# A change to a kernel

A Trainium2 kernel in Tile for eight cores. Each change is traced through the code before it is run; then its result is given, and at the end why.

## The inputs

From the reference program:

~~~python
kernel_name = 'mk_adaln_d1_jaxref_r4_ba4b26'
~~~

The reference program's inputs, by name, type and shape, before any split over the cores:

~~~text
L0_attn_inputs: bfloat16 [8, 1024, 256]
L0_attn_w_in: bfloat16 [768, 256]
L0_attn_w_out: bfloat16 [256, 256]
L0_attn_b_out: bfloat16 [256]
L0_ffn_W_r: bfloat16 [256, 256]
L0_ffn_W_k: bfloat16 [256, 256]
L0_ffn_W_v: bfloat16 [256, 256]
L0_ffn_mu_r: bfloat16 [256]
L0_ffn_mu_k: bfloat16 [256]
L0_c: bfloat16 [8, 256]
L0_wmod: bfloat16 [256, 1536]
~~~

## The kernel

This version passes the check below.

~~~python
import concourse.bass as bass
import concourse.tile as tile
from concourse import mybir
from concourse.libnrt import ArmIdentity, get_dma_mask_from_physical, logical_to_physical_core_id
BF = mybir.dt.bfloat16
F32 = mybir.dt.float32
ALU = mybir.AluOpType
ACT = mybir.ActivationFunctionType
AX = ("core_a", "core_b", "hbm")
NB = 8
H, HD = 16, 16
EPS = 1e-5
def input_shard_spec():
    return {"L0_attn_inputs": (AX, None, None), "L0_c": (AX, None)}
def _target(arm):
    base = arm.logical - arm.logical % 8
    phys = logical_to_physical_core_id(base)
    return phys, ArmIdentity(phys, n=128).pa
def kernel(tc, ins, outs):
    nc = tc.nc
    x_d, w_in_d, w_out_d, b_out_d = (ins[k] for k in ("L0_attn_inputs", "L0_attn_w_in", "L0_attn_w_out", "L0_attn_b_out"))
    wr_d, wk_d, wv_d = ins["L0_ffn_W_r"], ins["L0_ffn_W_k"], ins["L0_ffn_W_v"]
    mur_d, muk_d, c_d, wmod_d = ins["L0_ffn_mu_r"], ins["L0_ffn_mu_k"], ins["L0_c"], ins["L0_wmod"]
    out_d = outs[0]
    RING = 2
    LAG = 4
    import contextlib
    with contextlib.ExitStack() as st:
        cst = st.enter_context(tc.sbuf_pool(name="cst", bufs=1))
        wk = st.enter_context(tc.sbuf_pool(name="wk", bufs=8))
        pp = st.enter_context(tc.sbuf_pool(name="pp", bufs=LAG + 3))
        ps_s = st.enter_context(tc.psum_pool(name="ps_s", bufs=RING))
        ps_a = st.enter_context(tc.psum_pool(name="ps_a", bufs=1))
        ps_m = st.enter_context(tc.psum_pool(name="ps_m", bufs=7 - 2 * RING))
        st.enter_context(tc.manual_schedule())
        xs = cst.tile([128, NB, 256], BF, name="xs")
        xv = x_d[0, :, :].rearrange("(b p) d -> p b d", p=128)
        win = cst.tile([128, 6, 256], BF, name="win")
        wiv = w_in_d[:, :].rearrange("(k p) d -> p k d", p=128)
        wmod = cst.tile([128, 2, 1536], BF, name="wmod")
        wmv = wmod_d[:, :].rearrange("(k p) e -> p k e", p=128)
        ccol = cst.tile([128, 2], BF, name="ccol")
        bcol = cst.tile([128, 2], BF, name="bcol")
        mur = cst.tile([128, 2], BF, name="mur")
        muk = cst.tile([128, 2], BF, name="muk")
        wout = cst.tile([128, 2, 256], BF, name="wout")
        wr = cst.tile([128, 2, 256], BF, name="wr")
        wkk = cst.tile([128, 2, 256], BF, name="wkk")
        wv = cst.tile([128, 2, 256], BF, name="wv")
        nc.sync.dma_start(out=xs[:, 0:2, :], in_=xv[:, 0:2, :])
        nc.scalar.dma_start(out=ccol[:], in_=c_d[0, :].rearrange("(k p) -> p k", p=128))
        nc.sync.dma_start(out=win[:, 0:4, :], in_=wiv[:, 0:4, :])
        nc.sync.dma_start(out=wmod[:, :, 0:512], in_=wmv[:, :, 0:512])
        nc.sync.dma_start(out=win[:, 4:6, :], in_=wiv[:, 4:6, :])
        nc.sync.dma_start(out=xs[:, 2:4, :], in_=xv[:, 2:4, :])
        nc.sync.dma_start(out=wmod[:, :, 512:1536], in_=wmv[:, :, 512:1536])
        for t, d in ((bcol, b_out_d), (mur, mur_d), (muk, muk_d)):
            nc.sync.dma_start(out=t[:], in_=d[:].rearrange("(k p) -> p k", p=128))
        for t, d in ((wout, w_out_d), (wr, wr_d), (wkk, wk_d), (wv, wv_d)):
            nc.sync.dma_start(out=t[:], in_=d[:, :].rearrange("(k p) d -> p k d", p=128))
        nc.sync.dma_start(out=xs[:, 4:8, :], in_=xv[:, 4:8, :])
        onesb = cst.tile([128, 512], BF, name="onesb")
        nc.vector.memset(onesb[:], 1.0)
        ident = cst.tile([128, 128], BF, name="ident")
        nc.gpsimd.affine_select(out=ident[:], in_=onesb[:, 0:128], compare_op=ALU.is_equal, fill=0.0, base=0,
                                pattern=[[-1, 128]], channel_multiplier=1)
        neghalf = cst.tile([128, 4], F32, name="neghalf")
        nc.gpsimd.memset(neghalf[:], -0.5)
        hm4 = cst.tile([128, 4, 2], F32, name="hm4")
        nc.gpsimd.memset(hm4[:], 0.25)
        nc.gpsimd.affine_select(out=hm4[:], in_=hm4[:], compare_op=ALU.is_ge, fill=0.0, base=0,
                                pattern=[[-16, 4], [-64, 2]], channel_multiplier=1)
        nc.gpsimd.affine_select(out=hm4[:], in_=hm4[:], compare_op=ALU.is_ge, fill=0.0, base=15,
                                pattern=[[16, 4], [64, 2]], channel_multiplier=-1)
        hm = cst.tile([128, 4], F32, name="hm")
        nc.vector.tensor_reduce(out=hm[:], in_=hm4[:], op=ALU.max, axis=mybir.AxisListType.X)
        KT = cst.tile([128, 2, 1024], BF, name="KT")
        QM = cst.tile([128, NB, 2, 4, 128], BF, name="QM")
        V = cst.tile([128, NB, H, HD + 1], BF, name="V")
        h2T = cst.tile([128, 2, 1026], BF, name="h2T")
        xb = cst.tile([128, NB, 256], BF, name="xb")
        y = cst.tile([128, NB, 256], BF, name="y")
        rec = cst.tile([128, NB, H], F32, name="rec")
        recv = cst.tile([128, 8, NB, 256], BF, name="recv")
        wu = ps_s.tile([128, 512], F32, name="wu", tag="S")
        for _ in range(6):
            nc.tensor.matmul(wu[:], lhsT=onesb[:, 0:128], rhs=onesb[:], start=True, stop=True)
        sil = cst.tile([128, 2, 2], BF, name="sil")
        def mod_cols(lo, hi):
            pm = ps_m.tile([128, hi - lo], F32, name="pmod", tag="m")
            for m in range(lo, hi):
                for k in range(2):
                    for s in range(2):
                        nc.tensor.matmul(pm[:, m - lo:m - lo + 1], lhsT=wmod[:, k, m * 128:(m + 1) * 128],
                                         rhs=sil[:, k, s:s + 1], start=(k + s == 0), stop=(k + s == 2))
            return pm
        modT = cst.tile([128, 12], F32, name="modT")
        winT = cst.tile([128, 2, 768], BF, name="winT")
        def ln_stats(src, name):
            st6 = wk.tile([128, 6], F32, name=name + "st", tag=name + "st")
            nc.vector.bn_stats(out=st6[:], in_=src)
            mv = wk.tile([128, 2], F32, name=name + "mv", tag=name + "mv")
            nc.vector.bn_aggr(out=mv[:], in_=st6[:])
            ve = wk.tile([128, 1], F32, name=name + "ve", tag=name + "ve")
            nc.vector.tensor_scalar(out=ve[:], in0=mv[:, 1:2], scalar1=EPS, scalar2=None, op0=ALU.add)
            rs = wk.tile([128, 1], F32, name=name + "rs", tag=name + "rs")
            nc.gpsimd.tensor_tensor(out=rs[:], in0=ve[:], in1=neghalf[:, 0:1], op=ALU.pow)
            return mv[:, 0:1], rs[:]
        mv1 = cst.tile([128, NB, 2], F32, name="mv1")
        ve1 = cst.tile([128, NB], F32, name="ve1")
        rs1 = cst.tile([128, NB], F32, name="rs1")
        def ln1_moments(i):
            st6 = wk.tile([128, 6], F32, name="l1st", tag="l1st")
            nc.vector.bn_stats(out=st6[:], in_=xs[:, i, :])
            nc.vector.bn_aggr(out=mv1[:, i, :], in_=st6[:])
        def ln1_rstd(lo, hi):
            nc.vector.tensor_scalar(out=ve1[:, lo:hi], in0=mv1[:, lo:hi, 1], scalar1=EPS, scalar2=None, op0=ALU.add)
            nc.gpsimd.tensor_tensor(out=rs1[:, lo:hi], in0=ve1[:, lo:hi], in1=neghalf[:, 0:hi - lo], op=ALU.pow)
        def ln_apply(src, mv, rs, name):
            xn = wk.tile([128, 256], BF, name=name + "xn", tag=name + "xn")
            nc.vector.tensor_scalar(out=xn[:], in0=src, scalar1=mv, scalar2=rs, op0=ALU.subtract, op1=ALU.mult)
            return xn
        def to_T(xn, dst, sc, bi, name, act=False):
            pt = ps_m.tile([128, 2, 128], BF, name=name, tag="m")
            for k in range(2):
                nc.tensor.transpose(pt[:, k, :], xn[:, k * 128:(k + 1) * 128], ident[:])
            for k in range(2):
                if act and k == 0:
                    nc.scalar.activation(out=dst(k), in_=pt[:, k, :], func=ACT.Identity, scale=sc[:, k:k + 1], bias=bi[:, k:k + 1])
                else:
                    nc.vector.tensor_scalar(out=dst(k), in0=pt[:, k, :], scalar1=sc[:, k:k + 1], scalar2=bi[:, k:k + 1],
                                            op0=ALU.mult, op1=ALU.add)
        def prep(i, early=False):
            xn = ln_apply(xs[:, i, :], mv1[:, i, 0:1], rs1[:, i:i + 1], "l1")
            yield
            hT = wk.tile([128, 2, 128], BF, name="hT", tag="hT")
            to_T(xn, lambda k: hT[:, k, :], modT[:, 2:4], modT[:, 0:2], "phT", act=early)
            yield
            pk = ps_m.tile([128, 2, 2, 128], F32, name="pqk", tag="m")
            for s in range(2):
                for g in range(2):
                    for k in range(2):
                        nc.tensor.matmul(pk[:, s, g, :], lhsT=winT[:, k, s * 256 + g * 128:s * 256 + (g + 1) * 128], rhs=hT[:, k, :],
                                         start=(k == 0), stop=(k == 1))
            qT = wk.tile([128, 2, 128], BF, name="qT", tag="qT")
            nc.vector.tensor_copy(out=qT[:], in_=pk[:, 0, :, :])
            if early:
                nc.scalar.activation(out=KT[:, :, i * 128:(i + 1) * 128], in_=pk[:, 1, :, :], func=ACT.Copy)
            else:
                nc.vector.tensor_copy(out=KT[:, :, i * 128:(i + 1) * 128], in_=pk[:, 1, :, :])
            for e in range(4):
                nc.vector.tensor_scalar(out=QM[:, i, :, e, :], in0=qT[:], scalar1=hm[:, e:e + 1], scalar2=None, op0=ALU.mult)
            yield
            pv = ps_m.tile([128, 256], F32, name="pv", tag="m")
            for k in range(2):
                nc.tensor.matmul(pv[:], lhsT=hT[:, k, :], rhs=winT[:, k, 512:768], start=(k == 0), stop=(k == 1))
            nc.vector.tensor_copy(out=V[:, i, :, 0:HD], in_=pv[:].rearrange("p (h d) -> p h d", h=H))
            yield
        def ln1_late():
            for i in range(4, NB):
                ln1_moments(i)
                if i % 2:
                    yield
            ln1_rstd(4, NB)
            yield
        W = {}
        gates = cst.tile([128, 4], F32, name="gates")
        mus = cst.tile([128, 8], F32, name="mus")
        bbc = cst.tile([128, 256], BF, name="bbc")
        def weights2():
            pm = mod_cols(4, 12)
            nc.vector.tensor_copy(out=modT[:, 4:12], in_=pm[:])
            yield
            nc.vector.tensor_scalar(out=modT[:, 8:10], in0=modT[:, 8:10], scalar1=1.0, scalar2=None, op0=ALU.add)
            sgs, abs_ = [], []
            for o, m, f in ((0, 4, 1.0), (2, 10, 0.5)):
                sg = cst.tile([128, 2], F32, name=f"sg{o}")
                nc.vector.tensor_scalar(out=sg[:], in0=modT[:, m:m + 2], scalar1=0.0, scalar2=2.0 * f, op0=ALU.is_ge, op1=ALU.mult)
                ab = cst.tile([128, 2], F32, name=f"ab{o}")
                nc.vector.tensor_scalar(out=ab[:], in0=modT[:, m:m + 2], scalar1=-1.0, scalar2=0.25, op0=ALU.mult, op1=ALU.max)
                sgs.append(sg), abs_.append(ab)
            for o, m, f in ((0, 4, 1.0), (2, 10, 0.5)):
                nc.vector.tensor_tensor(out=abs_[o // 2][:], in0=modT[:, m:m + 2], in1=abs_[o // 2][:], op=ALU.max)
            for o, m in ((0, mur), (4, muk)):
                nc.vector.tensor_copy(out=mus[:, o:o + 2], in_=m[:])
                nc.vector.tensor_scalar(out=mus[:, o + 2:o + 4], in0=m[:], scalar1=-1.0, scalar2=1.0, op0=ALU.mult, op1=ALU.add)
            for o, m, f in ((0, 4, 1.0), (2, 10, 0.5)):
                nc.vector.scalar_tensor_tensor(out=gates[:, o:o + 2], in0=sgs[o // 2][:], scalar=-f, in1=abs_[o // 2][:], op0=ALU.add, op1=ALU.mult)
            yield
            bg = cst.tile([128, 2], F32, name="bg")
            nc.vector.tensor_tensor(out=bg[:], in0=bcol[:], in1=gates[:, 0:2], op=ALU.mult)
            bls = []
            for k in range(2):
                bl = cst.tile([128, 128], BF, name=f"bl{k}")
                nc.vector.tensor_scalar(out=bl[:], in0=onesb[:, 0:128], scalar1=bg[:, k:k + 1], scalar2=None, op0=ALU.mult)
                bls.append(bl)
            yield
            pb = ps_m.tile([128, 256], F32, name="pb", tag="m")
            for k in range(2):
                nc.tensor.matmul(pb[:, k * 128:(k + 1) * 128], lhsT=bls[k][:], rhs=ident[:], start=True, stop=True)
            nc.vector.tensor_copy(out=bbc[:], in_=pb[:])
            yield
            def tr(src, name):
                pt = ps_m.tile([128, 2, 256], BF, name=name, tag="m")
                for k in range(2):
                    for e in range(2):
                        nc.tensor.transpose(pt[:, k, e * 128:(e + 1) * 128], src[:, e, k * 128:(k + 1) * 128], ident[:])
                return pt
            for src, o, name in ((wout, 0, "woT"), (wv, 2, "wvT")):
                g = cst.tile([128, 2, 256], BF, name=name + "g")
                for e in range(2):
                    nc.vector.tensor_scalar(out=g[:, e, :], in0=src[:, e, :], scalar1=gates[:, o + e:o + e + 1], scalar2=None, op0=ALU.mult)
                yield
                pt = tr(g, name + "p")
                t = cst.tile([128, 2, 256], BF, name=name)
                nc.vector.tensor_copy(out=t[:], in_=pt[:])
                W[name] = t
                yield
            for src, o, name in ((wkk, 4, "wkT"), (wr, 0, "wrT")):
                pt = tr(src, name + "p")
                W[name] = [cst.tile([128, 2, 256], BF, name=f"{name}{s}") for s in range(2)]
                for s in range(2):
                    for k in range(2):
                        nc.vector.tensor_scalar(out=W[name][s][:, k, :], in0=pt[:, k, :], scalar1=mus[:, o + 2 * s + k:o + 2 * s + k + 1], scalar2=None, op0=ALU.mult)
                yield
        A = {}
        def normalise(i, acc):
            nc.vector.reciprocal(out=rec[:, i, :], in_=acc[:, :, HD])
            A[i] = cst.tile([128, H, HD], BF, name=f"A{i}")
            nc.vector.tensor_tensor(out=A[i][:], in0=acc[:, :, 0:HD], in1=rec[:, i, :].unsqueeze(2).to_broadcast([128, H, HD]), op=ALU.mult)
        def post(i, tail=False):
            pt = ps_m.tile([128, 2, 128], BF, name="paT", tag="m")
            Af = A[i][:].rearrange("p h d -> p (h d)")
            for k in range(2):
                nc.tensor.transpose(pt[:, k, :], Af[:, k * 128:(k + 1) * 128], ident[:])
            aT = wk.tile([128, 2, 128], BF, name="aT", tag="aT")
            nc.vector.tensor_copy(out=aT[:], in_=pt[:])
            nc.gpsimd.tensor_tensor(out=xb[:, i, :], in0=xs[:, i, :], in1=bbc[:], op=ALU.add)
            yield
            po = ps_m.tile([128, 256], F32, name="po", tag="m")
            for k in range(2):
                nc.tensor.matmul(po[:], lhsT=aT[:, k, :], rhs=W["woT"][:, k, :], start=(k == 0), stop=(k == 1))
            x1 = wk.tile([128, 256], BF, name="x1", tag="x1")
            nc.vector.tensor_tensor(out=x1[:], in0=po[:], in1=xb[:, i, :], op=ALU.add)
            stats = ln_stats(x1[:], "l2")
            yield 3
            xn = ln_apply(x1[:], *stats, "l2")
            yield
            o = 2 + i * 128
            to_T(xn, lambda k: h2T[:, k, o:o + 128], modT[:, 8:10], modT[:, 6:8], "ph2T", act=tail)
            yield
            pk = ps_m.tile([128, 2, 128], F32, name="pfk", tag="m")
            for d in range(2):
                n = 0
                for s in range(2):
                    for k in range(2):
                        nc.tensor.matmul(pk[:, d, :], lhsT=W["wkT"][s][:, k, d * 128:(d + 1) * 128], rhs=h2T[:, k, o - s:o - s + 128], start=(n == 0), stop=(n == 3))
                        n += 1
            kr = wk.tile([128, 2, 128], BF, name="kr", tag="kr")
            nc.vector.tensor_scalar(out=kr[:], in0=pk[:], scalar1=0.0, scalar2=None, op0=ALU.max)
            k2 = wk.tile([128, 2, 128], BF, name="k2", tag="k2")
            nc.vector.tensor_tensor(out=k2[:], in0=kr[:], in1=kr[:], op=ALU.mult)
            yield
            pr = ps_m.tile([128, 256], F32, name="pfr", tag="m")
            n = 0
            for s in range(2):
                for k in range(2):
                    nc.tensor.matmul(pr[:], lhsT=h2T[:, k, o - s:o - s + 128], rhs=W["wrT"][s][:, k, :], start=(n == 0), stop=(n == 3))
                    n += 1
            t = wk.tile([128, 256], BF, name="t", tag="t")
            nc.scalar.activation(out=t[:], in_=pr[:], func=ACT.Tanh, scale=0.5)
            yield
            pv = ps_m.tile([128, 256], F32, name="pfv", tag="m")
            for d in range(2):
                nc.tensor.matmul(pv[:], lhsT=k2[:, d, :], rhs=W["wvT"][:, d, :], start=(d == 0), stop=(d == 1))
            u = wk.tile([128, 256], BF, name="u", tag="u")
            nc.vector.scalar_tensor_tensor(out=u[:], in0=t[:], scalar=1.0, in1=pv[:], op0=ALU.add, op1=ALU.mult)
            nc.vector.tensor_tensor(out=y[:, i, :], in0=x1[:], in1=u[:], op=ALU.add)
            yield
        ov = out_d[:, :, :].rearrange("r (b p) d -> p r b d", p=128)
        with tc.collective(replica_groups=[list(range(8))], shared_outs=[recv[:]], sems=NB) as cc:
            def send(i):
                for arm in tc.SwitchCoreId([mybir.EngineType.Pool, mybir.EngineType.SP], n=128):
                    phys, pa = _target(arm)
                    r = arm.logical % 8
                    if r:
                        cc.remote_dma(recv[:, r, i, :], y[:, i, :], remote_sem=cc.sems[i], pid=pa.pnc, routing_id=pa.rid,
                                      dma_engine_mask=get_dma_mask_from_physical(int(arm), phys))
                    else:
                        if i == 0:
                            cc.wait_entry_barrier(synchronizes=[recv[:]])
                        tot = 0
                        for q in range(int(arm) // 8 * 8, int(arm) // 8 * 8 + 8):
                            if q != int(arm):
                                tot += bin(get_dma_mask_from_physical(q, int(arm))).count("1")
                        cc.wait_inc(cc.sems[i], tot, acquire=[recv[:, 1:8, i, :]])
                        nc.sync.dma_start(out=ov[:, 0, i, :], in_=y[:, i, :])
                        nc.sync.dma_start(out=ov[:, 1:8, i, :], in_=recv[:, 1:8, i, :])
            units = [(i, j, g) for i in range(NB) for j in [i] + list(range(i)) for g in range(2)]
            N = len(units)
            first_of = {i: min(n for n, x in enumerate(units) if x[0] == i) for i in range(NB)}
            last_of = {i: max(n for n, x in enumerate(units) if x[0] == i) for i in range(NB)}
            acc = {}
            pend = {}
            def scores(n):
                i, j, g = units[n]
                S = ps_s.tile([128, 2, 4, 128], F32, name="S", tag="S")
                for t in range(2):
                    b = 64 * t
                    nc.tensor.matmul(S[:, t], lhsT=KT[b:b + 64, g, j * 128:(j + 1) * 128], rhs=QM[b:b + 64, i, g],
                                     start=True, stop=True, tile_position=(b, 0))
                P = pp.tile([128, 8, 128], BF, name="P", tag="P")
                nc.scalar.activation(out=P[:], in_=S[:].rearrange("p t e q -> p (t e) q"), func=ACT.Exp)
                if j == i:
                    nc.gpsimd.affine_select(out=P[:], in_=P[:], compare_op=ALU.is_ge, fill=0.0, base=0,
                                            pattern=[[0, 8], [1, 128]], channel_multiplier=-1)
                pend[n] = P
            def values(n):
                i, j, g = units[n]
                P = pend.pop(n)
                if n == first_of[i]:
                    acc[i] = ps_a.tile([128, H, HD + 1], F32, name="acc", tag="acc")
                for e in range(8):
                    h = g * 8 + e
                    nc.tensor.matmul(acc[i][:, h, :], lhsT=P[:, e, :], rhs=V[:, j, h, :],
                                     start=(n == first_of[i] and e == 0), stop=(n == last_of[i] and e == 7), skip_group_check=True)
                if n == last_of[i]:
                    normalise(i, acc.pop(i))
            ln1_moments(0)
            th = cst.tile([128, 2], F32, name="th")
            nc.scalar.activation(out=th[:], in_=ccol[:], func=ACT.Tanh, scale=0.5)
            ch = cst.tile([128, 2], F32, name="ch")
            nc.vector.tensor_scalar(out=ch[:], in0=ccol[:], scalar1=0.5, scalar2=None, op0=ALU.mult)
            silf = cst.tile([128, 2], F32, name="silf")
            nc.vector.scalar_tensor_tensor(out=silf[:], in0=th[:], scalar=1.0, in1=ch[:], op0=ALU.add, op1=ALU.mult)
            nc.vector.tensor_copy(out=sil[:, :, 0], in_=silf[:])
            nc.vector.tensor_tensor(out=sil[:, :, 1], in0=silf[:], in1=sil[:, :, 0], op=ALU.subtract)
            ln1_moments(1)
            ln1_rstd(0, 2)
            nc.gpsimd.memset(V[:, :, :, HD:HD + 1], 1.0)
            nc.gpsimd.memset(h2T[:, :, 0:2], 0.0)
            pT = ps_s.tile([128, 4, 256], BF, name="pwT", tag="S")
            for e in range(4):
                for k in range(2):
                    nc.tensor.transpose(pT[:, e, k * 128:(k + 1) * 128], win[:, e, k * 128:(k + 1) * 128], ident[:])
            nc.scalar.activation(out=winT[:, :, 0:256].rearrange("p k (e f) -> p e k f", e=2),
                                 in_=pT[:, 0:2, :].rearrange("p e (k f) -> p e k f", k=2), func=ACT.Copy)
            xns = prep(0, True), prep(1, True)
            for x in xns:
                next(x)
            nc.vector.tensor_copy(out=winT[:, :, 256:512].rearrange("p k (e f) -> p e k f", e=2),
                                  in_=pT[:, 2:4, :].rearrange("p e (k f) -> p e k f", k=2))
            pm = mod_cols(0, 4)
            nc.vector.tensor_copy(out=modT[:, 0:2], in_=pm[:, 0:2])
            nc.vector.tensor_scalar(out=modT[:, 2:4], in0=pm[:, 2:4], scalar1=1.0, scalar2=None, op0=ALU.add)
            next(xns[0])
            next(xns[1])
            next(xns[0])
            pT2 = ps_s.tile([128, 2, 256], BF, name="pwT2", tag="S")
            for e in range(2):
                for k in range(2):
                    nc.tensor.transpose(pT2[:, e, k * 128:(k + 1) * 128], win[:, 4 + e, k * 128:(k + 1) * 128], ident[:])
            nc.scalar.activation(out=winT[:, :, 512:768].rearrange("p k (e f) -> p e k f", e=2),
                                 in_=pT2[:].rearrange("p e (k f) -> p e k f", k=2), func=ACT.Copy)
            scores(0)
            scores(1)
            next(xns[1])
            ln1_moments(2)
            ln1_moments(3)
            ln1_rstd(2, 4)
            for x in xns:
                for _ in x:
                    pass
            class Side:
                def __init__(self, name, gen, at):
                    self.name, self.gen, self.at = name, gen, at
            side = []
            done = set()
            sends = []
            def advance(x, now, gap):
                try:
                    w = next(x.gen)
                    x.at = now + max(gap, w or 0) if gap > 1 else now + 1
                except StopIteration:
                    side.remove(x)
                    done.add(x.name)
                    if x.name[0] == "o":
                        sends.append((now + 3, int(x.name[1:])))
            def step(now, rate, gap=2):
                ran = 0
                for x in list(side):
                    if ran < rate and x.at <= now and (x.name[0] != "o" or "w" in done):
                        advance(x, now, gap)
                        ran += 1
            def flush_sends(now):
                for x in list(sends):
                    if x[0] <= now:
                        send(x[1])
                        sends.remove(x)
            done |= {"p0", "p1"}
            for name, gen, at in (("p2", prep(2), 2), ("p3", prep(3), 3), ("l", ln1_late(), 6), ("w", weights2(), 5),
                                  ("p4", prep(4), 12), ("p5", prep(5), 18), ("p6", prep(6), 28), ("p7", prep(7), 42)):
                side.append(Side(name, gen, at))
            n = 2
            while n < N + LAG:
                if n < N:
                    i = units[n][0]
                    while i and f"p{i}" not in done:
                        advance([x for x in side if x.name == f"p{i}"][0], n, 1)
                    scores(n)
                if n >= LAG:
                    m = n - LAG
                    values(m)
                    if m == last_of[units[m][0]]:
                        side.append(Side(f"o{units[m][0]}", post(units[m][0], units[m][0] == NB - 1), n + 1))
                step(n, 2, 1 if n < 8 or n > 58 else 2)
                flush_sends(n)
                n += 1
            while side or sends:
                step(n, 3, 1)
                flush_sends(n)
                n += 1
~~~

## The check

Each version is built for the chip and then run in the instruction-level simulator with its race detector on. The run must end, and the outputs must be finite and agree with the reference within bounds. A version can fail by a data race, a semaphore race, a deadlock, NaN or inf, wrong values, a read of memory that it has not written, or a refusal by the build. The simulator fills memory that was never written with NaN and refuses most reads of bytes that still belong to an earlier tile. Tile gives a tile its slot at its first write; tiles of one tag take their slots in the order in which the code first writes them, while other ready work may be reordered; a deadlock over slots is found when the kernel is built.

## Change 1, to the kernel above

~~~diff
--- before.py
+++ after.py
@@ -23,6 +23,8 @@
     mur_d, muk_d, c_d, wmod_d = ins["L0_ffn_mu_r"], ins["L0_ffn_mu_k"], ins["L0_c"], ins["L0_wmod"]
     out_d = outs[0]
     RING = 2
+    DVE_RATE, PE_RATE = 0.9, 0.32
+    ACCS = 1
     LAG = 4
     import contextlib
     with contextlib.ExitStack() as st:
@@ -30,8 +32,8 @@
         wk = st.enter_context(tc.sbuf_pool(name="wk", bufs=8))
         pp = st.enter_context(tc.sbuf_pool(name="pp", bufs=LAG + 3))
         ps_s = st.enter_context(tc.psum_pool(name="ps_s", bufs=RING))
-        ps_a = st.enter_context(tc.psum_pool(name="ps_a", bufs=1))
-        ps_m = st.enter_context(tc.psum_pool(name="ps_m", bufs=7 - 2 * RING))
+        ps_a = st.enter_context(tc.psum_pool(name="ps_a", bufs=ACCS))
+        ps_m = st.enter_context(tc.psum_pool(name="ps_m", bufs=8 - ACCS - 2 * RING))
         st.enter_context(tc.manual_schedule())
         xs = cst.tile([128, NB, 256], BF, name="xs")
         xv = x_d[0, :, :].rearrange("(b p) d -> p b d", p=128)
@@ -74,6 +76,7 @@
                                 pattern=[[16, 4], [64, 2]], channel_multiplier=-1)
         hm = cst.tile([128, 4], F32, name="hm")
         nc.vector.tensor_reduce(out=hm[:], in_=hm4[:], op=ALU.max, axis=mybir.AxisListType.X)
+        hm3 = cst.tile([128, 2, 128], BF, name="hm3")
         KT = cst.tile([128, 2, 1024], BF, name="KT")
         QM = cst.tile([128, NB, 2, 4, 128], BF, name="QM")
         V = cst.tile([128, NB, H, HD + 1], BF, name="V")
@@ -132,10 +135,10 @@
                                             op0=ALU.mult, op1=ALU.add)
         def prep(i, early=False):
             xn = ln_apply(xs[:, i, :], mv1[:, i, 0:1], rs1[:, i:i + 1], "l1")
-            yield
+            yield 1, 0.5, 0.13
             hT = wk.tile([128, 2, 128], BF, name="hT", tag="hT")
             to_T(xn, lambda k: hT[:, k, :], modT[:, 2:4], modT[:, 0:2], "phT", act=early)
-            yield
+            yield 1, 0.66, 0.53
             pk = ps_m.tile([128, 2, 2, 128], F32, name="pqk", tag="m")
             for s in range(2):
                 for g in range(2):
@@ -148,21 +151,20 @@
                 nc.scalar.activation(out=KT[:, :, i * 128:(i + 1) * 128], in_=pk[:, 1, :, :], func=ACT.Copy)
             else:
                 nc.vector.tensor_copy(out=KT[:, :, i * 128:(i + 1) * 128], in_=pk[:, 1, :, :])
-            for e in range(4):
+                nc.gpsimd.tensor_tensor(out=QM[:, i, :, 3, :], in0=qT[:], in1=hm3[:], op=ALU.mult)
+                yield 1, 0.6, 0
+            for e in range(4 if early else 3):
                 nc.vector.tensor_scalar(out=QM[:, i, :, e, :], in0=qT[:], scalar1=hm[:, e:e + 1], scalar2=None, op0=ALU.mult)
-            yield
+            yield 1, 0.33, 0.26
             pv = ps_m.tile([128, 256], F32, name="pv", tag="m")
             for k in range(2):
                 nc.tensor.matmul(pv[:], lhsT=hT[:, k, :], rhs=winT[:, k, 512:768], start=(k == 0), stop=(k == 1))
             nc.vector.tensor_copy(out=V[:, i, :, 0:HD], in_=pv[:].rearrange("p (h d) -> p h d", h=H))
-            yield
         def ln1_late():
             for i in range(4, NB):
                 ln1_moments(i)
-                if i % 2:
-                    yield
+                yield 1, 0.45, 0
             ln1_rstd(4, NB)
-            yield
         W = {}
         gates = cst.tile([128, 4], F32, name="gates")
         mus = cst.tile([128, 8], F32, name="mus")
@@ -170,7 +172,7 @@
         def weights2():
             pm = mod_cols(4, 12)
             nc.vector.tensor_copy(out=modT[:, 4:12], in_=pm[:])
-            yield
+            yield 2, 0.85, 0
             nc.vector.tensor_scalar(out=modT[:, 8:10], in0=modT[:, 8:10], scalar1=1.0, scalar2=None, op0=ALU.add)
             sgs, abs_ = [], []
             for o, m, f in ((0, 4, 1.0), (2, 10, 0.5)):
@@ -186,7 +188,7 @@
                 nc.vector.tensor_scalar(out=mus[:, o + 2:o + 4], in0=m[:], scalar1=-1.0, scalar2=1.0, op0=ALU.mult, op1=ALU.add)
             for o, m, f in ((0, 4, 1.0), (2, 10, 0.5)):
                 nc.vector.scalar_tensor_tensor(out=gates[:, o:o + 2], in0=sgs[o // 2][:], scalar=-f, in1=abs_[o // 2][:], op0=ALU.add, op1=ALU.mult)
-            yield
+            yield 1, 0.45, 0
             bg = cst.tile([128, 2], F32, name="bg")
             nc.vector.tensor_tensor(out=bg[:], in0=bcol[:], in1=gates[:, 0:2], op=ALU.mult)
             bls = []
@@ -194,12 +196,12 @@
                 bl = cst.tile([128, 128], BF, name=f"bl{k}")
                 nc.vector.tensor_scalar(out=bl[:], in0=onesb[:, 0:128], scalar1=bg[:, k:k + 1], scalar2=None, op0=ALU.mult)
                 bls.append(bl)
-            yield
+            yield 2, 0.33, 0.13
             pb = ps_m.tile([128, 256], F32, name="pb", tag="m")
             for k in range(2):
                 nc.tensor.matmul(pb[:, k * 128:(k + 1) * 128], lhsT=bls[k][:], rhs=ident[:], start=True, stop=True)
             nc.vector.tensor_copy(out=bbc[:], in_=pb[:])
-            yield
+            yield 1, 0.4, 0
             def tr(src, name):
                 pt = ps_m.tile([128, 2, 256], BF, name=name, tag="m")
                 for k in range(2):
@@ -210,19 +212,19 @@
                 g = cst.tile([128, 2, 256], BF, name=name + "g")
                 for e in range(2):
                     nc.vector.tensor_scalar(out=g[:, e, :], in0=src[:, e, :], scalar1=gates[:, o + e:o + e + 1], scalar2=None, op0=ALU.mult)
-                yield
+                yield 1, 0.33, 0.26
                 pt = tr(g, name + "p")
                 t = cst.tile([128, 2, 256], BF, name=name)
                 nc.vector.tensor_copy(out=t[:], in_=pt[:])
                 W[name] = t
-                yield
+                yield 1, 0.4, 0
             for src, o, name in ((wkk, 4, "wkT"), (wr, 0, "wrT")):
                 pt = tr(src, name + "p")
                 W[name] = [cst.tile([128, 2, 256], BF, name=f"{name}{s}") for s in range(2)]
                 for s in range(2):
                     for k in range(2):
                         nc.vector.tensor_scalar(out=W[name][s][:, k, :], in0=pt[:, k, :], scalar1=mus[:, o + 2 * s + k:o + 2 * s + k + 1], scalar2=None, op0=ALU.mult)
-                yield
+                yield 1, 1.03, 0.26
         A = {}
         def normalise(i, acc):
             nc.vector.reciprocal(out=rec[:, i, :], in_=acc[:, :, HD])
@@ -236,19 +238,21 @@
             aT = wk.tile([128, 2, 128], BF, name="aT", tag="aT")
             nc.vector.tensor_copy(out=aT[:], in_=pt[:])
             nc.gpsimd.tensor_tensor(out=xb[:, i, :], in0=xs[:, i, :], in1=bbc[:], op=ALU.add)
-            yield
+            yield 1, 0.34, 0.26
             po = ps_m.tile([128, 256], F32, name="po", tag="m")
             for k in range(2):
                 nc.tensor.matmul(po[:], lhsT=aT[:, k, :], rhs=W["woT"][:, k, :], start=(k == 0), stop=(k == 1))
             x1 = wk.tile([128, 256], BF, name="x1", tag="x1")
             nc.vector.tensor_tensor(out=x1[:], in0=po[:], in1=xb[:, i, :], op=ALU.add)
+            if not tail:
+                yield 1, 0.5, 0
             stats = ln_stats(x1[:], "l2")
-            yield 3
+            yield 2, 0.26, 0
             xn = ln_apply(x1[:], *stats, "l2")
-            yield
+            yield 1, 0.5, 0.13
             o = 2 + i * 128
             to_T(xn, lambda k: h2T[:, k, o:o + 128], modT[:, 8:10], modT[:, 6:8], "ph2T", act=tail)
-            yield
+            yield 1, 0.33, 0.53
             pk = ps_m.tile([128, 2, 128], F32, name="pfk", tag="m")
             for d in range(2):
                 n = 0
@@ -259,8 +263,8 @@
             kr = wk.tile([128, 2, 128], BF, name="kr", tag="kr")
             nc.vector.tensor_scalar(out=kr[:], in0=pk[:], scalar1=0.0, scalar2=None, op0=ALU.max)
             k2 = wk.tile([128, 2, 128], BF, name="k2", tag="k2")
-            nc.vector.tensor_tensor(out=k2[:], in0=kr[:], in1=kr[:], op=ALU.mult)
-            yield
+            (nc.vector if tail else nc.gpsimd).tensor_tensor(out=k2[:], in0=kr[:], in1=kr[:], op=ALU.mult)
+            yield 1, 0, 0.53
             pr = ps_m.tile([128, 256], F32, name="pfr", tag="m")
             n = 0
             for s in range(2):
@@ -269,14 +273,13 @@
                     n += 1
             t = wk.tile([128, 256], BF, name="t", tag="t")
             nc.scalar.activation(out=t[:], in_=pr[:], func=ACT.Tanh, scale=0.5)
-            yield
+            yield 1, 0.34, 0.26
             pv = ps_m.tile([128, 256], F32, name="pfv", tag="m")
             for d in range(2):
                 nc.tensor.matmul(pv[:], lhsT=k2[:, d, :], rhs=W["wvT"][:, d, :], start=(d == 0), stop=(d == 1))
             u = wk.tile([128, 256], BF, name="u", tag="u")
             nc.vector.scalar_tensor_tensor(out=u[:], in0=t[:], scalar=1.0, in1=pv[:], op0=ALU.add, op1=ALU.mult)
-            nc.vector.tensor_tensor(out=y[:, i, :], in0=x1[:], in1=u[:], op=ALU.add)
-            yield
+            (nc.vector if tail else nc.gpsimd).tensor_tensor(out=y[:, i, :], in0=x1[:], in1=u[:], op=ALU.add)
         ov = out_d[:, :, :].rearrange("r (b p) d -> p r b d", p=128)
         with tc.collective(replica_groups=[list(range(8))], shared_outs=[recv[:]], sems=NB) as cc:
             def send(i):
@@ -327,6 +330,7 @@
                 if n == last_of[i]:
                     normalise(i, acc.pop(i))
             ln1_moments(0)
+            ln1_rstd(0, 1)
             th = cst.tile([128, 2], F32, name="th")
             nc.scalar.activation(out=th[:], in_=ccol[:], func=ACT.Tanh, scale=0.5)
             ch = cst.tile([128, 2], F32, name="ch")
@@ -336,9 +340,10 @@
             nc.vector.tensor_copy(out=sil[:, :, 0], in_=silf[:])
             nc.vector.tensor_tensor(out=sil[:, :, 1], in0=silf[:], in1=sil[:, :, 0], op=ALU.subtract)
             ln1_moments(1)
-            ln1_rstd(0, 2)
+            ln1_rstd(1, 2)
             nc.gpsimd.memset(V[:, :, :, HD:HD + 1], 1.0)
             nc.gpsimd.memset(h2T[:, :, 0:2], 0.0)
+            nc.vector.tensor_copy(out=hm3[:].rearrange("p k q -> p (k q)"), in_=hm[:, 3:4].to_broadcast([128, 256]))
             pT = ps_s.tile([128, 4, 256], BF, name="pwT", tag="S")
             for e in range(4):
                 for k in range(2):
@@ -346,8 +351,7 @@
             nc.scalar.activation(out=winT[:, :, 0:256].rearrange("p k (e f) -> p e k f", e=2),
                                  in_=pT[:, 0:2, :].rearrange("p e (k f) -> p e k f", k=2), func=ACT.Copy)
             xns = prep(0, True), prep(1, True)
-            for x in xns:
-                next(x)
+            next(xns[0])
             nc.vector.tensor_copy(out=winT[:, :, 256:512].rearrange("p k (e f) -> p e k f", e=2),
                                   in_=pT[:, 2:4, :].rearrange("p e (k f) -> p e k f", k=2))
             pm = mod_cols(0, 4)
@@ -356,15 +360,16 @@
             next(xns[0])
             next(xns[1])
             next(xns[0])
-            pT2 = ps_s.tile([128, 2, 256], BF, name="pwT2", tag="S")
+            next(xns[1])
+            scores(0)
+            next(xns[1])
+            scores(1)
+            pT2 = ps_m.tile([128, 2, 256], BF, name="pwT2", tag="m")
             for e in range(2):
                 for k in range(2):
                     nc.tensor.transpose(pT2[:, e, k * 128:(k + 1) * 128], win[:, 4 + e, k * 128:(k + 1) * 128], ident[:])
-            nc.scalar.activation(out=winT[:, :, 512:768].rearrange("p k (e f) -> p e k f", e=2),
-                                 in_=pT2[:].rearrange("p e (k f) -> p e k f", k=2), func=ACT.Copy)
-            scores(0)
-            scores(1)
-            next(xns[1])
+            nc.vector.tensor_copy(out=winT[:, :, 512:768].rearrange("p k (e f) -> p e k f", e=2),
+                                  in_=pT2[:].rearrange("p e (k f) -> p e k f", k=2))
             ln1_moments(2)
             ln1_moments(3)
             ln1_rstd(2, 4)
@@ -372,51 +377,55 @@
                 for _ in x:
                     pass
             class Side:
-                def __init__(self, name, gen, at):
-                    self.name, self.gen, self.at = name, gen, at
+                def __init__(self, name, gen, at, dve=0.3, pe=0.0):
+                    self.name, self.gen, self.at, self.dve, self.pe = name, gen, at, dve, pe
             side = []
-            done = set()
+            done = {"p0", "p1"}
             sends = []
-            def advance(x, now, gap):
+            credit = [0.0, 0.0]
+            def advance(x, now):
+                credit[0] -= x.dve
+                credit[1] -= x.pe
                 try:
-                    w = next(x.gen)
-                    x.at = now + max(gap, w or 0) if gap > 1 else now + 1
+                    w, x.dve, x.pe = next(x.gen)
+                    x.at = now + w
                 except StopIteration:
                     side.remove(x)
                     done.add(x.name)
                     if x.name[0] == "o":
                         sends.append((now + 3, int(x.name[1:])))
-            def step(now, rate, gap=2):
-                ran = 0
+            def step(now):
                 for x in list(side):
-                    if ran < rate and x.at <= now and (x.name[0] != "o" or "w" in done):
-                        advance(x, now, gap)
-                        ran += 1
+                    if x.at <= now and (x.name[0] != "o" or "w" in done) and credit[0] > 0 and (x.pe == 0 or credit[1] > 0):
+                        advance(x, now)
             def flush_sends(now):
                 for x in list(sends):
                     if x[0] <= now:
                         send(x[1])
                         sends.remove(x)
-            done |= {"p0", "p1"}
-            for name, gen, at in (("p2", prep(2), 2), ("p3", prep(3), 3), ("l", ln1_late(), 6), ("w", weights2(), 5),
+            for name, gen, at in (("p2", prep(2), 2), ("p3", prep(3), 3), ("w", weights2(), 6), ("l", ln1_late(), 6),
                                   ("p4", prep(4), 12), ("p5", prep(5), 18), ("p6", prep(6), 28), ("p7", prep(7), 42)):
                 side.append(Side(name, gen, at))
             n = 2
             while n < N + LAG:
+                credit[0] = min(credit[0] + DVE_RATE, 1.2)
+                credit[1] = min(credit[1] + PE_RATE, 0.6)
                 if n < N:
                     i = units[n][0]
                     while i and f"p{i}" not in done:
-                        advance([x for x in side if x.name == f"p{i}"][0], n, 1)
+                        advance([x for x in side if x.name == f"p{i}"][0], n)
                     scores(n)
                 if n >= LAG:
                     m = n - LAG
                     values(m)
                     if m == last_of[units[m][0]]:
-                        side.append(Side(f"o{units[m][0]}", post(units[m][0], units[m][0] == NB - 1), n + 1))
-                step(n, 2, 1 if n < 8 or n > 58 else 2)
+                        credit[0] -= 0.5
+                        side.append(Side(f"o{units[m][0]}", post(units[m][0], units[m][0] == NB - 1), n + 1, 0.2, 0.13))
+                step(n)
                 flush_sends(n)
                 n += 1
             while side or sends:
-                step(n, 3, 1)
+                credit[:] = 9.0, 9.0
+                step(n)
                 flush_sends(n)
                 n += 1
~~~

### Trace

1. The hunks in order.
 - Constants `DVE_RATE`, `PE_RATE` and `ACCS = 1` are added, and the PSUM pools are written with `ACCS`.
 - `hm3` [128, 2, 128] bf16 is new in `cst`.
 - `prep` yields tuples (wait, dve, pe); its late form moves head 3 of `QM` to GpSimd and adds a yield.
 - `ln1_late` yields after every moment, and `ln1_rstd(4, NB)` is its last statement with no yield after it.
 - `weights2` yields tuples. `post` yields tuples, loses its closing yield and, when not tail, gains one after `x1` and moves `k2` and `y` to GpSimd.
 - The prologue splits `ln1_rstd`, fills `hm3`, reorders `next(xns[..])`, and moves `pT2` from tag "S" to tag "m" with a VectorE copy.
 - `Side`, `advance` and `step` use credits instead of a rate; "w" is listed before "l".

2. PSUM. `S` is 2*4*128*4 = 4096 bytes, 2 banks, times 2 bufs = 4. `acc` is 16*17*4 = 1088 bytes, 1 bank. `ps_m` is 8 - 1 - 4 = 3 banks, the former count. `pT2` is 2*256*2 = 1024 bytes, inside one "m" slot. Total 8 banks.

3. `hm3` takes 512 bytes per partition. Its writer is `nc.vector.tensor_copy(out=hm3[:]..., in_=hm[:, 3:4].to_broadcast([128, 256]))` in the prologue, after the `tensor_reduce` that fills `hm`. The first reader is the GpSimd multiply in `prep(2)`, later in the code. Writer precedes reader.

4. GpSimd operands. `QM[:, i, :, 3, :]`, `qT` and `hm3`; `kr` and `k2`; `x1`, `u` and `y`: all are SBUF tiles. The Trainium skill's PSUM page bars GpSimd from PSUM, and no operand here is in PSUM. `pk` and `pv` are still read by VectorE. Legal.

5. Is the early `prep` order right? The yields come after the apply, after `to_T`, and after `QM`. The calls are x0 apply; `winT` 256:512; `modT` 0:4; x0 `to_T`; x1 apply; x0 `QM`; x1 `to_T`; `scores(0)`, which needs only block 0; x1 `QM`; `scores(1)`; `pT2` to `winT` 512:768; then both `pv`. `rs1` 0:1 and 1:2 are written earlier by `ln1_rstd(0, 1)` and `ln1_rstd(1, 2)`. Each read has a prior writer. The "S" sequence is wu, pT, S0, S1, with pT read out before S1.

6. Does every generator yield a triple for `w, x.dve, x.pe = next(x.gen)`? All yields of `prep`, `ln1_late`, `weights2` and `post` are replaced in the diff, so unpacking succeeds.

7. Does emission order still put `ln1_rstd(4, NB)` before `prep(4)` reads `rs1[:, 4:5]`? `prep`'s first stage is `ln_apply(xs[:, i, :], mv1[:, i, 0:1], rs1[:, i:i + 1], "l1")`. No `done` test guards "p4"; only `at` = 12 and credit do. "l" needs five advances: four moments, then rstd. The credits must be run by hand. The pair is (dve, pe), refilled by 0.9 and 0.32 and capped at 1.2 and 0.6.
 - n=2: (0.9, 0.32). p2 at 0.3 leaves 0.6.
 - n=3: (1.2, 0.6). p2 (0.5, 0.13), p3 0.3: (0.4, 0.47).
 - n=4: (1.2, 0.6). p2 (0.66, 0.53), p3 (0.5, 0.13): (0.04, -0.06).
 - n=5: (0.94, 0.26). Block 0 ends, minus 0.5; p2 0.6: (-0.16, 0.26).
 - n=6: (0.74, 0.58). Forced p2 (0.33, 0.26) ends; p3 (0.66, 0.53): (-0.25, -0.21).
 - n=7: (0.65, 0.11). p3 0.6; w 0.3: -0.25, w at 9.
 - n=8: (0.65, 0.43). p3 (0.33, 0.26) ends; l 0.3 emits moments 4: (0.02, 0.17).

8. Continued.
 - n=9: 0.92, block 1 ends, minus 0.5 gives 0.42; w 0.85: -0.43.
 - n=10: 0.47; w 0.45 leaves 0.02 with w at 12; l 0.45 emits moments 5: -0.43.
 - n=11: 0.47; l emits moments 6: 0.02.
 - n=12: 0.92. p3 is done, so nothing is forced, and block 2 ends only at n = 11 + 4 = 15, so nothing is debited. w 0.33 leaves 0.59. l 0.45 emits moments 7 and leaves 0.14; l.at becomes 13. Next in the list is p4, with `at` 12 <= 12, pe 0 and credit 0.14 > 0: it advances.

 So p4's `ln_apply` on `xs[:, 4, :]` is emitted at n=12, while `ln1_rstd(4, NB)` cannot be emitted before n=13.

9. Could another line have written `rs1[:, 4:5]`? Its writers are `ln1_rstd(0, 1)`, `(1, 2)`, `(2, 4)` and `(4, NB)`, so columns 4 to 7 have no writer before this read. `rs1` is its own `cst` tile with one buffer. Tile derives dependencies from code order, so the later GpSimd `pow` becomes a write after this read and is made to wait for it. The scalar operand of the VectorE `tensor_scalar` therefore comes from bytes never written. `mv1[:, 4, 0:1]` was written at n=8, so only the scale is missing.

10. Did the old order close this? There "l" began by n=6 and did two moments per trip, while p4 began at 12. The extra yields and the shared credit, with "w" now listed before "l" and spending that credit first, remove that margin.

11. The remaining places, briefly. Posts wait for "w" in `done`. Each `wk` tag sees at most 8 allocations against 8 bufs, so the longer life of `x1` costs no slot. `y` on GpSimd is ordered before `remote_dma` by Tile. The PSUM reads in each stage end before its yield, so no ring deadlock shows.

12. Weighing: the early read of `rs1[:, 4:5]` is fixed by host-side arithmetic and occurs on every schedule. It is met long before outputs are compared. The value would be the NaN fill, so a NaN report is the near alternative, but the fault itself is a read of memory that no instruction has yet written. The forecast is failure by an unwritten read.

Verdict before the run: it reads memory that it has not written, or goes out of bounds (chance of passing: 4 in 100).

### Result

The version read memory that it had not written, or went out of bounds.

~~~text
concourse.bass_interp.WorkerFailure: Worker process crashed during simulation: 1 (exit code 1), 2 (exit code 1), 3 (exit code 1), 4 (exit code 1), 5 (exit code 1), 6 (exit code 1), 7 (exit code 1), 8 (exit code 1)
Worker 1 raised RuntimeError: Attempt to read data for sbuf tensor rs1_173 (id: 36) accessed memory that's uninitialized
(The other workers' errors are in this exception's `raised`, and on stderr.)
~~~

## Trying a fix

Steps 7 to 9 of the trace found this fault. The uninitialized `rs1_173` in the message is `rs1`, whose columns 4 to 7 are written only by `ln1_rstd(4, NB)`; "p4" reads column 4 one turn earlier. The repair must hold "p4" to "p7" until "l" is in `done`.

~~~diff
--- before.py
+++ after.py
@@ -397,5 +397,5 @@
             def step(now):
                 for x in list(side):
-                    if x.at <= now and (x.name[0] != "o" or "w" in done) and credit[0] > 0 and (x.pe == 0 or credit[1] > 0):
+                    if x.at <= now and (x.name[0] != "o" or "w" in done) and (x.name[0] != "p" or x.name < "p4" or "l" in done) and credit[0] > 0 and (x.pe == 0 or credit[1] > 0):
                         advance(x, now)
             def flush_sends(now):
~~~

At n=12 the guard holds "p4" and 0.14 credit stays. At n=13 the credit is 1.04; "w" takes 0.4 and "l" 0.45, so `ln1_rstd(4, NB)` is emitted before "p4". The forced advance skips the guard but reaches "p4" only at n=20, when "l" is done. No space total changes. What remains is a fault hidden behind the crash, such as a post overtaking the previous one's `h2T` column, or a slot deadlock from the new order; neither appears in the code order. Chance of passing: 88 in 100.

The patched version passed the check.

The run confirms that the guard clears the unwritten read and that no further fault shows in the simulator; the patched version was not run on a chip. The patch cures the fault: "p4" now follows the rstd at n = 13. The forced advance still lacks the test and rests on "l" ending before n = 20. Advancing "l" to its end there first would remove that dependence.

## Why change 1 failed

The deciding rule comes from the code and from Tile's tracking of dependencies by access history: a read traced before its write is not made to wait for it. Before the change, "l" ran at n = 6, 7 and 8, two moments in each of the first two trips and the rstd in the third, so the rstd preceded 12. A chip would be harmed: block 4 would be scaled by whatever bytes lay in that column.

The trace in hindsight. The forecast was right. Steps 7 and 8 decided it by running the credits to 0.14 at n = 12, and step 9 closed it by listing the writers. A recount of the credits and of the block ends at n = 5, 9 and 15 agrees. The result settles step 12's doubt between a NaN report and an unwritten read: the simulator stopped on the read itself. Step 10's margin is confirmed by the code. The trace named no second fault, and the patched version showed none.

To carry over. When a change re-paces generators that emit code under a budget, rerun the scheduler by hand and check that each stage's producer is emitted before its consumer. A start number such as `at` does not by itself put a consumer after its producer: the producer may still need more advances when that number is reached.
